# A change to a kernel

A Trainium2 kernel in raw Bass. Each change is traced through the code before it is run; then its result is given, and at the end why.

## The inputs

From the reference program:

~~~python
kernel_name = 'mk_vit_tower_d2_tok_img768_r4_2e6e39'
~~~

The reference program's inputs, by name, type and shape:

~~~text
x: float32 [32, 128, 192, 1]
L0_tok_dw_w: float32 [192, 1, 7, 1]
L0_tok_pw_w: float32 [192, 192]
L0_tok_pw_b: float32 [192]
L0_tok_ln_g: float32 [192]
L0_tok_ln_b: float32 [192]
L0_attn_e: float32 [2, 512, 192]
L0_attn_p: float32 [2, 512, 192]
L0_attn_ln_w: float32 [192]
L0_attn_W_qk: float32 [12, 192]
L0_attn_W_o: float32 [192, 2304]
L0_attn_wte: float32 [50257, 192]
L0_ffn_moe0_W1: float32 [192, 768]
L0_ffn_moe0_b1: float32 [768]
L0_ffn_moe0_W2: float32 [768, 192]
L0_ffn_moe0_b2: float32 [192]
L0_ffn_A1_W: float32 [5, 192, 768]
L0_ffn_A1_b: float32 [5, 768]
L0_ffn_A2_W: float32 [5, 768, 192]
L0_ffn_A2_b: float32 [5, 192]
L0_ffn_G_W: float32 [6, 192, 2]
L0_ffn_mids: int32 [64]
L1_attn_W_qkv: float32 [12, 16, 48]
L1_attn_b_qkv: float32 [12, 48]
L1_attn_W_out: float32 [192, 192]
L1_attn_b_out: float32 [192]
L1_ffn_in_weight: float32 [768, 192]
L1_ffn_in_bias: float32 [768]
L1_ffn_out_weight: float32 [768, 192]
~~~

## The kernel

This version passes the check below. Parts that the changes do not touch are left out, as marked.

~~~python
from contextlib import ExitStack
import concourse.bass as bass
from concourse import mybir
F32 = mybir.dt.float32
F32R = mybir.dt.float32r
ALU = mybir.AluOpType
ACT = mybir.ActivationFunctionType
AX = mybir.AxisListType
B, L, D = 32, 128, 192
DC = D // 2
TAPS, HALO = 7, 3
QUAD = 4
# ... lines 13 to 15 left out
H = 12
HG = 4
BANK = 512
# ... lines 19 to 24 left out
EPS_TOK, EPS_LN = 1e-6, 1e-5
# ... lines 26 to 31 left out
        for lo, hi, at in parts:
# ... lines 33 to 37 left out
FF_LOADS = 6
SCALE = float(D) ** -0.5
def f32(ap):
    return ap.bitcast(F32)
def mixing_phase(nc, io, keep):
    with ExitStack() as ctx:
        def sb(name, shape, dt=F32):
            return ctx.enter_context(nc.sbuf_tensor(name, shape, dt))
        def psum(name, shape, dt=F32):
            return ctx.enter_context(nc.psum_tensor(name, shape, dt))
        def sem(name):
            return ctx.enter_context(nc.semaphore(name))
        h, ident, nhalf, identr = keep["h"], keep["ident"], keep["nhalf"], keep["identr"]
# ... lines 51 to 58 left out
        wqk = sb("wqk", [DC, 2, H])
# ... lines 60 to 63 left out
        stats = sb("stats", [L, 2, 6])
# ... lines 65 to 71 left out
        xn = [sb(f"xn{q}", [L, 2 * D], F32R) for q in range(2)]
        xs = [sb(f"xs{q}", [L, 3, L], F32R) for q in range(2)]
        xt = [sb(f"xt{q}", [DC, 2, L]) for q in range(2)]
        ys = sb("ys", [DC, 2, H, L])
        nmax = sb("nmax", [L, 2, H])
        rsum = sb("rsum", [L, 2, H])
        rinv = sb("rinv", [L, 2, H])
        probs = sb("probs", [L, 2, H, L])
        probs_t = sb("probs_t", [L, H, L])
# ... lines 81 to 90 left out
        s_ps = psum("s_ps", [L, 3, BANK])
# ... lines 92 to 96 left out
        ff_in = sem("ff_in")
# ... lines 98 to 125 left out
        s_ready = sem("s_ready")
        maskr_ready = sem("maskr_ready")
        nmax_ready = sem("nmax_ready")
        exp_ready = sem("exp_ready")
        rinv_step = sem("rinv_step")
        rinv_ready = sem("rinv_ready")
        probs_ready = sem("probs_ready")
        pt_in_bank = sem("pt_in_bank")
        g_in_bank = sem("g_in_bank")
        pv_ready = sem("pv_ready")
        h_added = sem("h_added")
# ... lines 137 to 205 left out
            def normalise(k, q):
                pool.wait_ge(rinv_ready, k + 1)
                nc.gpsimd.tensor_tensor(probs[:, q], probs[:, q], rinv[:, q, :, None].to_broadcast([L, H, L]),
                                        ALU.mult).then_inc(probs_ready, 1)
# ... lines 210 to 239 left out
        def _(dve):
# ... lines 241 to 281 left out
            def take_xs(k, q):
                dve.wait_ge(xs_in_bank, k + 1)
                nc.vector.tensor_copy(xs[q][:].rearrange("p a b -> p (a b)"), ring[0][:, 0:3 * L]).then_inc(bank_free[0], 1)
# ... lines 285 to 288 left out
            def row_max(k, q, j):
                dve.wait_ge(s_ready, 3 * k + j + 1)
                nc.vector.tensor_reduce(nmax[:, q, HG * j:HG * j + HG], s_ps[:, j, :].rearrange("p (h l) -> p h l", l=L),
                                        AX.X, ALU.max, negate=True).then_inc(nmax_ready, 1)
            def inverse_sum(k, q):
                dve.wait_ge(exp_ready, 3 * k + 3)
                nc.vector.reciprocal(rinv[:, q, :], rsum[:, q, :]).then_inc(rinv_step, 1)
                dve.wait_ge(rinv_step, k + 1)
                nc.vector.tensor_scalar(rinv[:, q, :], rinv[:, q, :], nreg[:], None, ALU.mult).then_inc(rinv_ready, 1)
            def add_to_h(k):
                dve.wait_ge(pv_ready, k + 1)
                nc.vector.tensor_tensor(h[:, k, :], o_ps[:, 0:D], h[:, k, :], ALU.add).then_inc(h_added, 1)
# ... lines 301 to 361 left out
            def sum_heads(i):
                rows = 64 if i == 3 else L
# ... lines 364 to 400 left out
        def _(act):
# ... lines 402 to 411 left out
            def take_probs_t(k):
                for j in range(3):
                    act.wait_ge(pt_in_bank, k * 3 + (j + 1))
                    nc.scalar.activation(probs_t[:, HG * j:HG * j + HG, :].rearrange("p h l -> p (h l)"), ring[j][:],
                                         ACT.Copy).then_inc(bank_free[j], 1)
            def exps(k, q, j):
                act.wait_ge(nmax_ready, 3 * k + j + 1)
                for i in range(HG * j, HG * j + HG):
                    ins = nc.scalar.activation(probs[:, q, i, :], s_ps[:, j, L * (i % HG):L * (i % HG) + L],
                                               ACT.Exp, bias=nmax[:, q, i:i + 1], accum_out=rsum[:, q, i:i + 1])
                ins.then_inc(exp_ready, 1)
# ... lines 423 to 427 left out
            def tap0(run):
                lo, hi = conv_images(run)
                for c in range(2):
                    nc.scalar.activation(conv_part(run, c), x_pad[:, c, lo:hi, 0:L], ACT.Identity,
                                         scale=taps[:, c, 0:1]).then_inc(tap0_ready, 1)
# ... lines 433 to 472 left out
        def _(pe):
# ... lines 474 to 499 left out
            def scores(k, q):
# ... lines 501 to 514 left out
            def transpose_probs(k, q, used):
                pe.wait_ge(probs_ready, k + 1)
                for j in range(3):
                    wait_bank(j, used[j])
                    for i in range(HG):
                        ins = nc.tensor.transpose(ring[j][:, L * i:L * i + L], probs[:, q, HG * j + i, :], ident[:])
                    ins.then_inc(pt_in_bank, 1)
# ... lines 522 to 532 left out
            def attend(k, q):
                for j in range(H):
                    ins = nc.tensor.matmul(o_ps[:, 0:D], probs_t[:, j, :], g[q][:, D * j:D * j + D], start=(j == 0),
                                           stop=(j == H - 1))
                ins.then_inc(pv_ready, 1)
# ... lines 538 to 581 left out
            pe.wait_ge(h_added, 30)
# ... lines 583 to 585 left out
            pe.wait_ge(exp_ready, 3 * B)
# ... lines 587 to 595 left out
            pe.wait_ge(h_added, 31)
            attend(31, 1)
PAIR = 2
NPAIR = B // PAIR
NCLS = 6
NEXP = 5
HD = D // H
ROWS = 4
GR = H // ROWS
# ... lines 605 to 610 stand in the diff
        sp.dma_start(h[i:i + 1, lo:hi, :], res[B * q + lo:B * q + hi, t, :]).then_inc(stored, 16)
def feed_forward_phase(nc, io, keep, layer):
    with ExitStack() as ctx:
        def sb(name, shape, dt=F32):
            return ctx.enter_context(nc.sbuf_tensor(f"{name}_f{layer}", shape, dt))
        def psum(name, shape, dt=F32):
            return ctx.enter_context(nc.psum_tensor(f"{name}_f{layer}", shape, dt))
        def sem(name):
            return ctx.enter_context(nc.semaphore(f"{name}_f{layer}"))
        h, ident, nhalf, identr = keep["h"], keep["ident"], keep["nhalf"], keep["identr"]
        first = layer == 0
        T2 = PAIR * L
        raw1, raw2, b1, w1, w2 = keep["raw1"], keep["raw2"], keep["b1"], keep["w1"], keep["w2"]
        xf = sb("xf", [L, PAIR, D])
        xn = [sb(f"xn{q}", [L, PAIR, 2 * D], F32R) for q in range(2)]
        xs = [sb(f"xs{q}", [128, 3, T2], F32R) for q in range(2)]
# ... lines 627 to 629 left out
        stats = sb("stats", [L, PAIR, 6])
        mv = sb("mv", [L, 2, PAIR, 2])
        rstd = sb("rstd", [L, 2, PAIR])
        if first:
            b2, att = keep["b2"], keep["att"]
            Q, R = 3, 3 * B
# ... lines 636 to 659 left out
        rstd_ready = sem("rstd_ready")
# ... lines 661 to 663 left out
        x_in_bank = sem("x_in_bank")
# ... lines 665 to 668 left out
        g_lo = sem("g_lo")
        out_ready = sem("out_ready")
# ... lines 671 to 677 stand in the diff
            w_lo = sem("w_lo")
            w_pad = sem("w_pad")
# ... lines 680 to 686 stand in the diff
            c_rstd_ready = sem("c_rstd_ready")
            c_xf_ready = sem("c_xf_ready")
# ... lines 689 to 692 left out
            exp_ready = sem("exp_ready")
# ... lines 694 to 701 left out
        def _(sp):
            if first:
# ... lines 704 to 710 left out
                sp.dma_start(cls["gw"][:], io["gw"].rearrange("(c p) n -> p c n", c=2)).then_inc(cls_in, 16)
                for t in range(2):
# ... lines 713 to 734 stand in the diff
                sp.wait_ge(h_added, BREAK)
                store_class_tokens(sp, h, res, 0, BREAK * PAIR, res_stored)
                sp.wait_ge(res_stored, 16 * NCLS)
            else:
                out_v = io["out"].rearrange("b l d -> l b d")
                with sp.Fori(0, NPAIR) as u:
                    sp.wait_ge(h_added, u + 1)
                    sp.dma_start(out_v[:, bass.ds(u * PAIR, PAIR), :], h[:, bass.ds(u * PAIR, PAIR), :]).then_inc(stored, 16)
                sp.wait_ge(stored, 16 * NPAIR)
        @block.gpsimd
        def _(pool):
            def rstd_of(u, q):
                pool.wait_ge(stats_ready, u + 1)
                nc.gpsimd.tensor_tensor(rstd[:, q, :], mv[:, q, :, 1], nhalf[:].to_broadcast([L, PAIR]),
                                        ALU.pow).then_inc(rstd_ready, 1)
            def add_b2(u):
                pool.wait_ge(xf_ready, u * PAIR + PAIR)
                pair = bass.ds(u * PAIR, PAIR) if not isinstance(u, int) else slice(u * PAIR, u * PAIR + PAIR)
                nc.gpsimd.tensor_tensor(h[:, pair, :], h[:, pair, :], b2[:, None, :].to_broadcast([L, PAIR, D]),
                                        ALU.add).then_inc(b2_added, 1)
# ... lines 755 to 764 stand in the diff
            rstd_of(3, 1)
            rstd_of(4, 0)
            if first:
                add_b2(3)
                pool.wait_ge(c_var_ready, 1)
                nc.gpsimd.tensor_tensor(c_rstd[:], c_mv[:, :, 1], nhalf[0:R].to_broadcast([R, 2]),
                                        ALU.pow).then_inc(c_rstd_ready, 1)
# ... lines 772 to 782 left out
        def _(dve):
            def normalise(u, q):
                for i in range(PAIR):
                    nc.vector.bn_stats(stats[:, i], h[:, u * PAIR + i, :])
                    dve.drain()
                    ins = nc.vector.bn_aggr(mv[:, q, i], stats[:, i])
                ins.then_inc(stats_step, 1)
                dve.wait_ge(stats_step, u + 1)
                nc.vector.tensor_scalar(mv[:, q, :, 1], mv[:, q, :, 1], EPS_LN, None, ALU.add).then_inc(stats_ready, 1)
            def centre(u, q):
                dve.wait_ge(rstd_ready, u + 1)
                for i in range(PAIR):
                    nc.vector.tensor_scalar(xf[:, i, :], h[:, u * PAIR + i, :], mv[:, q, i, 0:1], rstd[:, q, i:i + 1],
                                            ALU.subtract, ALU.mult).then_inc(xf_ready, 1)
            def low_part(u, q):
                dve.wait_ge(xn_hi, u + 1)
                nc.vector.tensor_tensor(xn[q][:, :, D:2 * D], xf[:], f32(xn[q][:, :, 0:D]),
                                        ALU.subtract).then_inc(xn_lo, 1)
                dve.wait_ge(xn_lo, u + 1)
            def take_xs(u, q):
                for i in range(PAIR):
                    dve.wait_ge(x_in_bank, u * PAIR + (i + 1))
                    nc.vector.tensor_copy(xs[q][:, :, L * i:L * i + L],
                                          x_ps[i][:, 0:3 * L].rearrange("p (s l) -> p s l", l=L)).then_inc(xs_ready, 1)
# ... lines 807 to 810 left out
            def add_to_h(u):
                if first:
                    dve.wait_ge(b2_added, u + 1)
                dve.wait_ge(out_ready, u + 1)
                hp = h[:, bass.ds(u * PAIR, PAIR), :] if not isinstance(u, int) else h[:, u * PAIR:u * PAIR + PAIR, :]
                nc.vector.tensor_tensor(hp, out_ps[:, :, 0:D], hp, ALU.add).then_inc(half_added, 1)
                dve.wait_ge(half_added, u + 1)
                nc.vector.tensor_tensor(hp, out_ps[:, :, D:2 * D], hp, ALU.add).then_inc(h_added, 1)
# ... lines 819 to 833 left out
            def class_gates():
                dve.wait_ge(lg_in_bank, 1)
                for t in range(2):
                    for q in range(Q):
                        rows, i = slice(B * q, B * q + B), 2 * q + t
                        at = 2 * NCLS * t + 2 * i
# ... lines 840 to 890 left out
            if first:
                nc.vector.memset(f32(w1[64:128, 4, :]), 0.0).then_inc(w_pad, 1)
                dve.wait_ge(w_hi, 3)
                nc.vector.tensor_tensor(w1[:, 3, :], raw1[:, 0, :], f32(w1[:, 0, :]), ALU.subtract).then_inc(w_lo, 1)
                nc.vector.tensor_tensor(w1[0:64, 4, :], raw1[0:64, 1, :], f32(w1[0:64, 1, :]),
                                        ALU.subtract).then_inc(w_lo, 1)
# ... lines 897 to 900 left out
            if first:
                dve.wait_ge(w_hi, 4)
                nc.vector.tensor_tensor(w2[:, :, 1, :], raw2[:], f32(w2[:, :, 0, :]), ALU.subtract).then_inc(w_lo, 1)
# ... lines 904 to 908 left out
            if first:
                dve.wait_ge(tok_in, 16 * NCLS)
# ... lines 911 to 916 left out
            with dve.Fori(0, (BREAK - 2) // 2) as it:
                for q in range(2):
                    step(it * 2 + (2 + q), q, True, True, True, True, True)
            if first:
                dve.wait_ge(xt_in_bank, 1)
                nc.vector.tensor_copy(xt[:].rearrange("p c t r -> p (c t r)"), xt_ps).then_inc(xt_ready, 1)
                add_to_h(BREAK - 1)
                class_gates()
                dve.wait_ge(cls_in, 16 * (2 * NEXP + 7))
# ... lines 926 to 934 stand in the diff
            def high_part(u, q):
                act.wait_ge(xf_ready, u * PAIR + PAIR)
                nc.scalar.activation(xn[q][:, :, 0:D], xf[:], ACT.Copy).then_inc(xn_hi, 1)
            def gelu(u, q, i):
                act.wait_ge(hid_in_bank, u * 3 + (i + 1))
                if not (isinstance(u, int) and u == 0):
                    act.wait_ge(g_lo, u * 3 + (i - 2))
                for c in (2 * i, 2 * i + 1):
                    ins = nc.scalar.activation(gf[:, c, :], hid_ps[i][:, T2 * (c % 2):T2 * (c % 2) + T2], ACT.Gelu,
                                               bias=b1[:, c:c + 1])
# ... lines 945 to 947 left out
                nc.scalar.activation(gh[q][:, c], gf[:, c], ACT.Copy).then_inc(g_hi, 1)
# ... lines 949 to 956 left out
            def class_experts():
                act.wait_ge(lg_shifted, 1)
                nc.scalar.activation(ge[:], lg[:], ACT.Exp).then_inc(exp_ready, 1)
                for e in range(NEXP):
                    n = 2 * B if e < Q else R
                    for half in range(2):
                        act.wait_ge(c_hid_in_bank, 2 * e + half + 1)
# ... lines 964 to 995 left out
        def _(pe):
# ... lines 997 to 1005 left out
            def hidden(u, q):
                pe.wait_ge(xs_ready, u * PAIR + PAIR)
                for c in range(HJ):
                    bank, at = hid_ps[c // 2], T2 * (c % 2)
# ... lines 1010 to 1035 left out
            def transpose_classes():
                pe.wait_ge(c_xf_ready, 2)
                for t in range(2):
                    for c in range(2):
                        at = (2 * c + t) * R
# ... lines 1041 to 1046 left out
            def class_experts():
# ... lines 1048 to 1072 left out
                for t in range(2):
# ... lines 1074 to 1076 left out
                    for q in range(Q):
                        rows = slice(B * q, B * q + B)
# ... lines 1079 to 1111 left out
def attention_phase(nc, io, keep):
    with ExitStack() as ctx:
        def sb(name, shape, dt=F32):
            return ctx.enter_context(nc.sbuf_tensor(f"{name}_a", shape, dt))
        def psum(name, shape, dt=F32):
            return ctx.enter_context(nc.psum_tensor(f"{name}_a", shape, dt))
        def sem(name):
# ... lines 1119 to 1143 stand in the diff
        cls_stored = sem("cls_stored")
        STORED = B - 4 * PAIR
# ... lines 1146 to 1166 stand in the diff
            load_feed_forward(sp, io, keep, "ffn1", ff_in)
            sp.wait_ge(cls_stored, 16 * NCLS)
# ... lines 1169 to 1412 stand in the diff
            return ctx.enter_context(nc.sbuf_tensor(name, shape, dt))
        keep = {
            "h": sb("h", [L, B, D]),
            "ident": sb("ident", [L, L]),
            "identr": sb("identr", [L, L], F32R),
            "nhalf": sb("nhalf", [L, 1]),
            "raw1": sb("raw1", [128, 3, HID]),
            "raw2": sb("raw2", [128, HJ, D]),
            "b1": sb("b1", [128, HJ]),
            "b2": sb("b2", [L, D]),
        }
        mixing_phase(nc, io, keep)
# ... lines 1425 to 1435 stand in the diff
            def cls_sb(name, shape):
                return classes.enter_context(nc.sbuf_tensor(f"cls_{name}", shape, F32))
# ... lines 1438 to 1449 left out
def kernel(**inputs):
    import numpy as np
    import concourse.bacc as bacc
# ... lines 1453 to 1458 stand in the diff
        "pw_w": get("L0_tok_pw_w").T,
        "pw_b": get("L0_tok_pw_b")[None],
        "ln_g": get("L0_tok_ln_g")[None],
        "ln_b": get("L0_tok_ln_b")[None],
        "ln_w": get("L0_attn_ln_w")[None],
        "w_qk": get("L0_attn_W_qk").T,
        "w_o": get("L0_attn_W_o").reshape(D, H, D).transpose(2, 1, 0).reshape(D, H * D),
        "wte": get("L0_attn_wte"),
        "ffn0_w1": get("L0_ffn_moe0_W1"),
        "ffn0_b1": get("L0_ffn_moe0_b1").reshape(HJ, 128).T,
        "ffn0_w2": get("L0_ffn_moe0_W2"),
        "ffn0_b2": get("L0_ffn_moe0_b2")[None],
        "a1": get("L0_ffn_A1_W"),
        "a1b": get("L0_ffn_A1_b").reshape(NEXP, HJ, 128).transpose(2, 0, 1),
# ... lines 1473 to 1483 stand in the diff
        "ident": np.eye(L, dtype=np.float32),
        "mask": np.triu(np.full((L, L), -1e30, np.float32), 1),
        "nreg": (1.0 / np.arange(1, L + 1, dtype=np.float32))[:, None].astype(np.float32),
    }
    nc = bacc.Bacc("TRN2", target_bir_lowering=False, num_devices=1)
    io, arrays = {}, {}
# ... lines 1490 to 1492 left out
        io[name] = nc.dram_tensor(f"in_{name}", a.shape, mybir.dt.from_np(a.dtype), kind="ExternalInput").ap()
# ... lines 1494 to 1497 left out
~~~

## The check

Each version is built for the chip and then run in the instruction-level simulator with its race detector on. The run must end, and the outputs must be finite and agree with the reference within bounds. A version can fail by a data race, a semaphore race, a deadlock, NaN or inf, wrong values, a read of memory that it has not written, or a refusal by the build. The simulator fills memory that was never written with NaN and refuses most reads of bytes that still belong to an earlier tile.

## Change 1, to the kernel above

~~~diff
--- before.py
+++ after.py
@@ -605,6 +605,7 @@
 GF = ROWS * HD
 GROUP_STACK = (0, 0, 1)
 ONE = HD
+HROWS = GF + 1
 def store_class_tokens(sp, h, res, lo, hi, stored):
     for i in range(NCLS):
         q, t = i // 2, i % 2
@@ -671,7 +672,7 @@
         half_added = sem("half_added")
         h_added = sem("h_added")
         stored = sem("stored")
-        ATT_LOADS = 8 * ROWS + 2
+        ATT_LOADS = 4
         cls = keep["cls"] if first else None
         if first:
             w_hi = sem("w_hi")
@@ -680,7 +681,6 @@
             b2_added = sem("b2_added")
             tok_in = sem("tok_in")
             cls_in = sem("cls_in")
-            pads_set = sem("pads_set")
             att_in = sem("att_in")
             c_step = sem("c_step")
             c_var_ready = sem("c_var_ready")
@@ -713,22 +713,8 @@
                     sp.dma_start(cls["b_high"][:, t, :], io["a2b"][3 + t:4 + t].to_broadcast([3 * B, D])).then_inc(cls_in, 16)
                 for q in range(3):
                     sp.dma_start(cls["b_low"][B * q:B * q + B, :], io["a2b"][q:q + 1].to_broadcast([B, D])).then_inc(cls_in, 16)
-                sp.wait_ge(pads_set, 4)
-                w = io["w_qkv"].rearrange("(g p) d e -> p d g e", p=ROWS)
-                for p in range(ROWS):
-                    for at, groups in ((0, slice(0, 1)), (GF, slice(1, GR))):
-                        rows = slice(at + HD * p, at + HD * p + HD)
-                        for i in range(2):
-                            sp.dma_start(att["wqk"][rows, groups, i, 32 * p:32 * p + HD],
-                                         w[p][:, groups, HD * i:HD * i + HD]).then_inc(att_in, 16)
-                        sp.dma_start(att["wv"][rows, groups, HD * p:HD * p + HD],
-                                     w[p][:, groups, 2 * HD:3 * HD]).then_inc(att_in, 16)
-                    sp.dma_start(att["bqk"][32 * p:32 * p + HD], io["b_qk"][p]).then_inc(att_in, 16)
-                sp.dma_start(att["bv"][:], io["b_v"].to_broadcast([L, D])).then_inc(att_in, 16)
-                w = io["w_out"].rearrange("(g p d) e -> p d g e", p=ROWS, g=GR)
-                for p in range(ROWS):
-                    sp.dma_start(att["wo"][32 * p:32 * p + HD], w[p]).then_inc(att_in, 16)
-                sp.dma_start(att["wo"][ONE:ONE + 1, 0, :], io["b_out"]).then_inc(att_in, 16)
+                for key in ("wq", "wk", "wv", "wo"):
+                    sp.dma_start(att[key][:], io[f"att_{key}"]).then_inc(att_in, 16)
                 sp.wait_ge(att_in, 16 * ATT_LOADS)
                 sp.wait_ge(cls_in, 16 * (2 * NEXP + 7))
                 sp.wait_ge(res_ready, 1)
@@ -755,10 +741,6 @@
             for u in range(3):
                 rstd_of(u, u % 2)
             if first:
-                nc.gpsimd.memset(att["wqk"][:].rearrange("p g i m -> p (g i m)"), 0.0).then_inc(pads_set, 1)
-                nc.gpsimd.memset(att["wv"][:], 0.0).then_inc(pads_set, 1)
-                nc.gpsimd.memset(att["bqk"][:], 0.0).then_inc(pads_set, 1)
-                nc.gpsimd.memset(att["wo"][:], 0.0).then_inc(pads_set, 1)
                 pool.wait_ge(tok_in, 16 * NCLS)
                 for u in range(3):
                     add_b2(u)
@@ -926,9 +908,6 @@
                 class_results()
             for u in range(BREAK, NPAIR):
                 step(u, u % 2, False, u + 3 < NPAIR, u + 2 < NPAIR, u + 1 < NPAIR, not (first and u == BREAK))
-                if u == NPAIR - 3 and first:
-                    dve.wait_ge(att_in, 16 * ATT_LOADS)
-                    nc.vector.tensor_scalar(att["bqk"][:, :, 0:1], att["bqk"][:, :, 0:1], SCALE, None, ALU.mult)
             add_to_h(NPAIR - 1)
         @block.scalar
         def _(act):
@@ -1119,25 +1098,28 @@
             return ctx.enter_context(nc.semaphore(f"{name}_a"))
         h, ident, nhalf = keep["h"], keep["ident"], keep["nhalf"]
         att = keep["att"]
-        wqk, wv, bqk, bv, wo = att["wqk"], att["wv"], att["bqk"], att["bv"], att["wo"]
         raw1, raw2, w1, w2 = keep["raw1"], keep["raw2"], keep["w1"], keep["w2"]
+        GL = GR * L
+        XBUF, KBUF = 5, 3
         stats = sb("stats", [L, 6])
         mv = sb("mv", [L, 2, 2])
         rstd = sb("rstd", [L, 2])
-        xn = [sb(f"xn{q}", [L, D]) for q in range(2)]
-        xs = [sb(f"xs{q}", [128, 2, L]) for q in range(2)]
+        xp = [sb(f"xp{i}", [L, GR, ROWS, 32]) for i in range(XBUF)]
+        kt = [sb(f"kt{i}", [128, GR, L]) for i in range(KBUF)]
         qt = [sb(f"qt{q}", [128, GR, L]) for q in range(2)]
-        kt = [sb(f"kt{q}", [128, GR, L]) for q in range(2)]
-        v = [sb(f"v{q}", [L, GR, ROWS, 32]) for q in range(2)]
-        nmax = sb("nmax", [L, 2, ROWS, GR])
-        probs = sb("probs", [L, 2, ROWS * GR, L])
-        probs_t = sb("probs_t", [L, ROWS * GR, L])
-        rsum = sb("rsum", [L, 2, ROWS * GR])
-        rinv = sb("rinv", [L, 2, ROWS * GR])
+        qm = sb("qm", [128, GR, L])
+        nmax = sb("nmax", [L, GR, ROWS, 32])
+        probs_t = [sb(f"probs_t{q}", [L, ROWS, GL]) for q in range(2)]
+        ones = sb("ones", [L, 32])
+        rinv = sb("rinv", [128, GR, L])
         ot = sb("ot", [128, GR, L])
-        s_ps = psum("s_ps", [L, ROWS, BANK])
-        r_ps = [psum(f"r_ps{i}", [128, BANK]) for i in range(4)]
-        pads_set = sem("pads_set")
+        aqk = sb("aqk", [128, GR, 128])
+        mvo = sb("mvo", [128, GR, D])
+        bank = psum("bank", [128, 8, BANK])
+        O, SUM, X, Q, NEG, Y = range(6)
+        def groups(b):
+            return bank[:, b, 0:GL].rearrange("m (g l) -> m g l", g=GR)
+        set_up = sem("set_up")
         ff_in = sem("ff_in")
         w1_hi = sem("w1_hi")
         w2_hi = sem("w2_hi")
@@ -1146,21 +1128,28 @@
         aggr_step = sem("aggr_step")
         var_ready = sem("var_ready")
         rstd_ready = sem("rstd_ready")
-        xn_ready = sem("xn_ready")
+        xp_ready = sem("xp_ready")
         x_in_bank = sem("x_in_bank")
+        kt_ready = sem("kt_ready")
         q_in_bank = sem("q_in_bank")
-        k_in_bank = sem("k_in_bank")
-        v_in_bank = sem("v_in_bank")
+        qt_ready = sem("qt_ready")
         s_ready = sem("s_ready")
         nmax_ready = sem("nmax_ready")
+        nmax_in_bank = sem("nmax_in_bank")
+        qm_ready = sem("qm_ready")
+        st_ready = sem("st_ready")
         exp_ready = sem("exp_ready")
-        pt_in_bank = sem("pt_in_bank")
         o_in_bank = sem("o_in_bank")
         rinv_ready = sem("rinv_ready")
-        probs_ready = sem("probs_ready")
+        ot_ready = sem("ot_ready")
         y_in_bank = sem("y_in_bank")
-        r_free = [sem(f"r_free{i}") for i in range(4)]
+        h_added = sem("h_added")
+        aqk_in_bank = sem("aqk_in_bank")
+        mvo_in_bank = sem("mvo_in_bank")
+        aqk_ready = sem("aqk_ready")
+        mvo_ready = sem("mvo_ready")
         block = ctx.enter_context(nc.Block())
+        FIRST, LAST = -5, B + 1
         @block.sync
         def _(sp):
             store_class_tokens(sp, h, keep["cls_res"], STORED, B, cls_stored)
@@ -1169,244 +1158,199 @@
             sp.wait_ge(ff_in, 16 * FF_LOADS)
         @block.gpsimd
         def _(pool):
-            def rstd_of(k, q):
+            def rstd_of(k):
                 pool.wait_ge(var_ready, k + 1)
-                nc.gpsimd.tensor_tensor(rstd[:, q:q + 1], mv[:, q, 1:2], nhalf[:], ALU.pow).then_inc(rstd_ready, 1)
-            def normalise(k, q):
-                for half in range(2):
-                    heads = slice(H // 2 * half, H // 2 * half + H // 2)
-                    pool.wait_ge(rinv_ready, k * 2 + (half + 1))
-                    nc.gpsimd.tensor_tensor(probs[:, q, heads], probs[:, q, heads],
-                                            rinv[:, q, heads, None].to_broadcast([L, H // 2, L]),
-                                            ALU.mult).then_inc(probs_ready, 1)
-            rstd_of(0, 0)
-            rstd_of(1, 1)
-            with pool.Fori(0, (B - 2) // 2) as it:
-                for q in range(2):
-                    rstd_of(it * 2 + (2 + q), q)
-                    normalise(it * 2 + q, q)
-            normalise(B - 2, 0)
-            normalise(B - 1, 1)
+                nc.gpsimd.tensor_tensor(rstd[:, k % 2:k % 2 + 1], mv[:, k % 2, 1:2], nhalf[:],
+                                        ALU.pow).then_inc(rstd_ready, 1)
+            for i in range(XBUF):
+                nc.gpsimd.memset(xp[i][:], 0.0).then_inc(set_up, 1)
+                pool.wait_ge(set_up, 2 * i + 1)
+                nc.gpsimd.memset(xp[i][:, :, :, ONE], 1.0).then_inc(set_up, 1)
+            nc.gpsimd.memset(ones[:], 1.0).then_inc(set_up, 1)
+            nc.gpsimd.memset(nmax[:], 0.0).then_inc(set_up, 1)
+            for k in range(B):
+                rstd_of(k)
+                if k == B // 2 + 6:
+                    pool.wait_ge(w1_hi, 1)
+                    nc.gpsimd.tensor_tensor(w1[:, 3, :], raw1[:, 0, :], f32(w1[:, 0, :]), ALU.subtract)
+                if k == B // 2 + 8:
+                    nc.gpsimd.tensor_tensor(w1[0:64, 4, :], raw1[0:64, 1, :], f32(w1[0:64, 1, :]), ALU.subtract)
+                if k == B // 2 + 12:
+                    pool.wait_ge(w2_hi, 1)
+                    nc.gpsimd.tensor_tensor(w2[:, :, 1, :], raw2[:], f32(w2[:, :, 0, :]), ALU.subtract)
         @block.vector
         def _(dve):
-            def variance(k, q):
+            def row_max(k):
+                dve.wait_ge(s_ready, k + 1)
+                for p in range(ROWS):
+                    nc.vector.tensor_reduce(nmax[:, :, p, ONE], groups(p), AX.X, ALU.max,
+                                            negate=True).then_inc(nmax_ready, 1)
+            def add_to_h(k):
+                dve.wait_ge(y_in_bank, k + 1)
+                nc.vector.tensor_tensor(h[:, k, :], bank[:, Y, 0:D], h[:, k, :], ALU.add).then_inc(h_added, 1)
+            def variance(k):
                 nc.vector.bn_stats(stats[:], h[:, k, :])
                 dve.drain()
-                nc.vector.bn_aggr(mv[:, q], stats[:]).then_inc(aggr_step, 1)
+                nc.vector.bn_aggr(mv[:, k % 2], stats[:]).then_inc(aggr_step, 1)
                 dve.wait_ge(aggr_step, k + 1)
-                nc.vector.tensor_scalar(mv[:, q, 1:2], mv[:, q, 1:2], EPS_LN, None, ALU.add).then_inc(var_ready, 1)
-            def centre(k, q):
+                nc.vector.tensor_scalar(mv[:, k % 2, 1:2], mv[:, k % 2, 1:2], EPS_LN, None, ALU.add).then_inc(var_ready, 1)
+            def subtract_max(k):
+                dve.wait_ge(nmax_in_bank, k + 1)
+                nc.vector.tensor_tensor(qm[:], groups(NEG), qt[k % 2][:], ALU.add).then_inc(qm_ready, 1)
+            def divide(k):
+                dve.wait_ge(o_in_bank, k + 1)
+                nc.vector.reciprocal(rinv[:], groups(SUM)).then_inc(rinv_ready, 1)
+                dve.wait_ge(rinv_ready, k + 1)
+                nc.vector.tensor_tensor(ot[:], groups(O), rinv[:], ALU.mult).then_inc(ot_ready, 1)
+            def centre(k):
                 dve.wait_ge(rstd_ready, k + 1)
-                nc.vector.tensor_scalar(xn[q][:], h[:, k, :], mv[:, q, 0:1], rstd[:, q:q + 1], ALU.subtract,
-                                        ALU.mult).then_inc(xn_ready, 1)
-            def take_xs(k, q):
-                dve.wait_ge(x_in_bank, k + 1)
-                nc.vector.tensor_copy(xs[q][:].rearrange("p g l -> p (g l)"), r_ps[0][:, 0:2 * L]).then_inc(r_free[0], 1)
-            def take_qk(k, q):
-                dve.wait_ge(q_in_bank, k + 1)
-                nc.vector.scalar_tensor_tensor(qt[q][:], r_ps[1][:, 0:GR * L].rearrange("p (g l) -> p g l", g=GR), SCALE,
-                                               bqk[:, :, 0:1].to_broadcast([128, GR, L]), ALU.mult,
-                                               ALU.add).then_inc(r_free[1], 1)
-                dve.wait_ge(k_in_bank, k + 1)
-                nc.vector.tensor_tensor(kt[q][:], r_ps[2][:, 0:GR * L].rearrange("p (g l) -> p g l", g=GR),
-                                        bqk[:, :, 1:2].to_broadcast([128, GR, L]), ALU.add).then_inc(r_free[2], 1)
-            def take_v(k, q):
-                dve.wait_ge(v_in_bank, k + 1)
-                nc.vector.tensor_tensor(v[q][:].rearrange("l g p d -> l (g p) d")[:, :, 0:HD],
-                                        r_ps[0][:, 0:D].rearrange("l (i d) -> l i d", i=H),
-                                        bv[:].rearrange("l (i d) -> l i d", i=H), ALU.add).then_inc(r_free[0], 1)
-            def row_max(k, q, half):
-                dve.wait_ge(s_ready, k * 2 + (half + 1))
-                nc.vector.tensor_reduce(nmax[:, q, 2 * half:2 * half + 2, :],
-                                        s_ps[:, 2 * half:2 * half + 2, 0:GR * L].rearrange(
-                                            "l p (g m) -> l p g m", g=GR),
-                                        AX.X, ALU.max, negate=True).then_inc(nmax_ready, 1)
-            def take_probs_t(k):
-                dve.wait_ge(pt_in_bank, k * 3 + 1)
-                nc.vector.tensor_copy(probs_t[:, 0:4, :].rearrange("t i l -> t (i l)"), r_ps[0][:]).then_inc(r_free[0], 1)
-            def inverse_sum(k, q, half):
-                heads = slice(H // 2 * half, H // 2 * half + H // 2)
-                dve.wait_ge(exp_ready, k * 2 + (half + 1))
-                nc.vector.reciprocal(rinv[:, q, heads], rsum[:, q, heads]).then_inc(rinv_ready, 1)
-            def add_to_h(k):
-                dve.wait_ge(y_in_bank, k + 1)
-                nc.vector.tensor_tensor(h[:, k, :], r_ps[3][:, 0:D], h[:, k, :], ALU.add).then_inc(r_free[3], 1)
-            def step(k, q, main, ahead2, ahead1, back1, back2):
-                if ahead2:
-                    variance(k + 2, q)
-                if main:
-                    row_max(k, q, 0)
-                if ahead1:
-                    take_xs(k + 1, 1 - q)
-                if ahead2:
-                    centre(k + 2, q)
-                if main:
-                    row_max(k, q, 1)
-                    inverse_sum(k, q, 0)
-                    take_v(k, q)
-                if ahead1:
-                    take_qk(k + 1, 1 - q)
-                if back2:
-                    add_to_h(k - 2)
-                if main:
-                    inverse_sum(k, q, 1)
-                if back1:
-                    take_probs_t(k - 1)
-            for q in range(2):
-                nc.vector.memset(v[q][:], 0.0).then_inc(pads_set, 1)
-            for k in range(2):
-                variance(k, k)
-                centre(k, k)
-            dve.wait_ge(pads_set, 2)
-            take_xs(0, 0)
-            take_qk(0, 0)
-            step(0, 0, True, True, True, False, False)
-            step(1, 1, True, True, True, True, False)
-            dve.wait_ge(cls_stored, 16 * NCLS)
-            with dve.Fori(0, (B - 4) // 2) as it:
-                for q in range(2):
-                    step(it * 2 + (2 + q), q, True, True, True, True, True)
-            step(B - 2, 0, True, False, True, True, True)
-            step(B - 1, 1, True, False, False, True, True)
-            dve.wait_ge(w1_hi, 1)
-            nc.vector.tensor_tensor(w1[:, 3, :], raw1[:, 0, :], f32(w1[:, 0, :]), ALU.subtract)
-            nc.vector.tensor_tensor(w1[0:64, 4, :], raw1[0:64, 1, :], f32(w1[0:64, 1, :]), ALU.subtract)
-            step(B, 0, False, False, False, True, True)
-            dve.wait_ge(w2_hi, 1)
-            nc.vector.tensor_tensor(w2[:, :, 1, :], raw2[:], f32(w2[:, :, 0, :]), ALU.subtract)
-            step(B + 1, 1, False, False, False, False, True)
+                q = k % 2
+                nc.vector.tensor_scalar(xp[k % XBUF][:].rearrange("l g p d -> l (g p) d")[:, :, 0:HD],
+                                        h[:, k, :].rearrange("l (i d) -> l i d", i=H), mv[:, q, 0:1], rstd[:, q:q + 1],
+                                        ALU.subtract, ALU.mult).then_inc(xp_ready, 1)
+            for t in range(FIRST, LAST):
+                if 0 <= t + 1 < B:
+                    row_max(t + 1)
+                if t + 5 == STORED:
+                    dve.wait_ge(cls_stored, 16 * NCLS)
+                if 0 <= t + 5 < B:
+                    variance(t + 5)
+                if t == FIRST:
+                    dve.wait_ge(set_up, 2 * XBUF + 2)
+                if 0 <= t - 1 < B:
+                    divide(t - 1)
+                if 0 <= t + 4 < B:
+                    centre(t + 4)
+                if 0 <= t + 1 < B:
+                    subtract_max(t + 1)
+                if 0 <= t - 1 < B:
+                    add_to_h(t - 1)
         @block.scalar
         def _(act):
-            def exps(k, q, half):
-                act.wait_ge(nmax_ready, k * 2 + (half + 1))
-                for p in (2 * half, 2 * half + 1):
-                    for g in range(GR):
-                        ins = nc.scalar.activation(probs[:, q, GR * p + g, :], s_ps[:, p, L * g:L * g + L], ACT.Exp,
-                                                   bias=nmax[:, q, p, g:g + 1],
-                                                   accum_out=rsum[:, q, GR * p + g:GR * p + g + 1])
-                ins.then_inc(exp_ready, 1)
-            def take_probs_t(k, i):
-                act.wait_ge(pt_in_bank, k * 3 + (i + 1))
-                nc.scalar.activation(probs_t[:, 4 * i:4 * i + 4, :].rearrange("t i l -> t (i l)"), r_ps[i][:],
-                                     ACT.Copy).then_inc(r_free[i], 1)
-            def take_o(k):
-                act.wait_ge(o_in_bank, k + 1)
-                nc.scalar.activation(ot[:].rearrange("p g l -> p (g l)"), r_ps[3][:, 0:GR * L], ACT.Identity,
-                                     bias=ident[:, ONE:ONE + 1]).then_inc(r_free[3], 1)
-            def step(k, q, main, back1, back2):
-                if main:
-                    exps(k, q, 0)
-                if back2:
-                    take_o(k - 2)
-                if main:
-                    exps(k, q, 1)
-                if back1:
-                    take_probs_t(k - 1, 1)
-                    take_probs_t(k - 1, 2)
-            step(0, 0, True, False, False)
-            step(1, 1, True, True, False)
-            with act.Fori(0, (B - 4) // 2) as it:
-                for q in range(2):
-                    step(it * 2 + (2 + q), q, True, True, True)
-            step(B - 2, 0, True, True, True)
-            step(B - 1, 1, True, True, True)
-            act.wait_ge(ff_in, 16 * FF_LOADS)
-            nc.scalar.activation(w1[:, 0:3, :], raw1[:], ACT.Copy).then_inc(w1_hi, 1)
-            step(B, 0, False, True, True)
-            nc.scalar.activation(w2[:, :, 0, :], raw2[:], ACT.Copy).then_inc(w2_hi, 1)
-            step(B + 1, 1, False, False, True)
+            def take_kt(k):
+                act.wait_ge(x_in_bank, k + 1)
+                nc.scalar.activation(kt[k % KBUF][:], groups(X), ACT.Copy).then_inc(kt_ready, 1)
+            def take_qt(k):
+                act.wait_ge(q_in_bank, k + 1)
+                nc.scalar.activation(qt[k % 2][:], groups(Q), ACT.Copy).then_inc(qt_ready, 1)
+            def exps(k):
+                act.wait_ge(st_ready, k + 1)
+                for p in range(ROWS):
+                    nc.scalar.activation(probs_t[k % 2][:, p, :], bank[:, ROWS + p, 0:GL], ACT.Exp).then_inc(exp_ready, 1)
+            act.wait_ge(aqk_in_bank, 1)
+            nc.scalar.activation(aqk[:], bank[:, 0:GR, 0:128], ACT.Copy, scale=SCALE).then_inc(aqk_ready, 1)
+            act.wait_ge(mvo_in_bank, 1)
+            nc.scalar.activation(mvo[:], bank[:, ROWS:ROWS + GR, 0:D], ACT.Copy).then_inc(mvo_ready, 1)
+            for t in range(FIRST, LAST):
+                if 0 <= t < B:
+                    exps(t)
+                if 0 <= t + 3 < B:
+                    take_kt(t + 3)
+                if 0 <= t + 2 < B:
+                    take_qt(t + 2)
+                if t == B // 2:
+                    act.wait_ge(ff_in, 16 * FF_LOADS)
+                    nc.scalar.activation(w1[:, 0:3, :], raw1[:], ACT.Copy).then_inc(w1_hi, 1)
+                if t == B // 2 + 4:
+                    nc.scalar.activation(w2[:, :, 0, :], raw2[:], ACT.Copy).then_inc(w2_hi, 1)
         @block.tensor
         def _(pe):
-            def wait_free(i, n):
-                if not (isinstance(n, int) and n <= 0):
-                    pe.wait_ge(r_free[i], n)
-            def transpose_x(k, q, used):
-                pe.wait_ge(xn_ready, k + 1)
-                wait_free(0, used)
-                for i in range(2):
-                    ins = nc.tensor.transpose(r_ps[0][:, L * i:L * i + L], xn[q][:, GF * i:GF * i + 128], ident[:])
-                ins.then_inc(x_in_bank, 1)
-            def project_qk(k, q, used_qk):
-                for i, ready in ((0, q_in_bank), (1, k_in_bank)):
-                    wait_free(1 + i, used_qk)
-                    for g in range(GR):
-                        ins = nc.tensor.matmul(r_ps[1 + i][:, L * g:L * g + L], wqk[:, g, i, :],
-                                               xs[q][:, GROUP_STACK[g], :], start=True, stop=True)
-                    ins.then_inc(ready, 1)
-            def project_v(k, q, used):
-                wait_free(0, used)
-                nc.tensor.matmul(r_ps[0][:, 0:2 * GF], xs[q][:, 0, :], wv[:, 0:2, :].rearrange("f g e -> f (g e)"),
-                                 start=True, stop=True)
-                nc.tensor.matmul(r_ps[0][:, 2 * GF:D], xs[q][:, 1, :], wv[:, 2, :], start=True,
-                                 stop=True).then_inc(v_in_bank, 1)
-            def scores(k, q, half):
-                if not (isinstance(k, int) and k == 0):
-                    pe.wait_ge(exp_ready, k * 2 + (half - 1))
+            def fold_weights():
                 for g in range(GR):
-                    for p in (2 * half, 2 * half + 1):
-                        rows = slice(32 * p, 32 * p + HD)
-                        ins = nc.tensor.matmul(s_ps[:, p, L * g:L * g + L], qt[q][rows, g, :], kt[q][rows, g, :],
-                                               start=True, stop=True)
-                ins.then_inc(s_ready, 1)
-            def transpose_probs(k, q, used):
-                for i in range(3):
-                    if i < 2:
-                        pe.wait_ge(probs_ready, k * 2 + (i + 1))
-                    wait_free(i, used[i])
-                    for j in range(4):
-                        ins = nc.tensor.transpose(r_ps[i][:, L * j:L * j + L], probs[:, q, 4 * i + j, :], ident[:])
-                    ins.then_inc(pt_in_bank, 1)
-            def attend(k, q, used_o):
-                wait_free(3, used_o)
+                    ins = nc.tensor.matmul(bank[:, g, 0:128], att["wq"][:, g, :], att["wk"][:, g, :], start=True,
+                                           stop=True)
+                ins.then_inc(aqk_in_bank, 1)
+                for g in range(GR):
+                    ins = nc.tensor.matmul(bank[:, ROWS + g, 0:D], att["wv"][:, g, :], att["wo"][:, g, :], start=True,
+                                           stop=True)
+                ins.then_inc(mvo_in_bank, 1)
+            def scores(k):
+                pe.wait_ge(qt_ready, k + 1)
+                pe.wait_ge(kt_ready, min(k + 2, B))
+                if k >= 3:
+                    pe.wait_ge(ot_ready, k - 2)
                 for g in range(GR):
                     for p in range(ROWS):
-                        ins = nc.tensor.matmul(r_ps[3][32 * p:32 * p + 32, L * g:L * g + L], v[q][:, g, p, :],
-                                               probs_t[:, GR * p + g, :], start=True, stop=True)
+                        rows = slice(32 * p, 32 * p + 32)
+                        ins = nc.tensor.matmul(bank[:, p, L * g:L * g + L], qt[k % 2][rows, g, :],
+                                               kt[k % KBUF][rows, g, :], start=True, stop=True)
+                ins.then_inc(s_ready, 1)
+            def scores_t(k):
+                pe.wait_ge(qm_ready, k + 1)
+                if k >= 2:
+                    pe.wait_ge(h_added, k - 1)
+                if k > 0:
+                    pe.wait_ge(exp_ready, ROWS * k)
+                for g in range(GR):
+                    for p in range(ROWS):
+                        rows = slice(32 * p, 32 * p + 32)
+                        ins = nc.tensor.matmul(bank[:, ROWS + p, L * g:L * g + L], kt[k % KBUF][rows, g, :],
+                                               qm[rows, g, :], start=True, stop=True)
+                ins.then_inc(st_ready, 1)
+            def attend(k, scored):
+                pe.wait_ge(exp_ready, ROWS * (k + 1))
+                pe.wait_ge(nmax_ready, ROWS * (scored - 1) + 1)
+                for g in range(GR):
+                    for p in range(ROWS):
+                        nc.tensor.matmul(bank[32 * p:32 * p + 32, O, L * g:L * g + L], xp[k % XBUF][:, g, p, :],
+                                         probs_t[k % 2][:, p, L * g:L * g + L], start=True, stop=True)
+                pe.wait_ge(nmax_ready, ROWS * (scored - 1) + 2)
+                for p in range(ROWS):
+                    ins = nc.tensor.matmul(bank[32 * p:32 * p + 32, SUM, 0:GL], ones[:], probs_t[k % 2][:, p, :],
+                                           start=True, stop=True)
                 ins.then_inc(o_in_bank, 1)
-            def project_out(k, used):
-                wait_free(3, used)
+            def transpose_x(k, scored):
+                if k == 0:
+                    pe.wait_ge(aqk_ready, 1)
+                pe.wait_ge(xp_ready, k + 1)
+                if scored > 0:
+                    pe.wait_ge(nmax_ready, ROWS * (scored - 1) + 3)
+                if k > 0:
+                    pe.wait_ge(kt_ready, k)
                 for g in range(GR):
-                    ins = nc.tensor.matmul(r_ps[3][:, 0:D], ot[:, g, :], wo[:, g, :], start=(g == 0), stop=(g == GR - 1))
+                    ins = nc.tensor.transpose(groups(X)[:, g], xp[k % XBUF][:, g].rearrange("l p d -> l (p d)"), ident[:])
+                ins.then_inc(x_in_bank, 1)
+            def project_q(k, scored):
+                pe.wait_ge(kt_ready, k + 1)
+                if k > 0:
+                    pe.wait_ge(qt_ready, k)
+                if scored > 0:
+                    pe.wait_ge(nmax_ready, ROWS * scored)
+                for g in range(GR):
+                    ins = nc.tensor.matmul(groups(Q)[:, g], aqk[:, g, :], kt[k % KBUF][:, g, :], start=True, stop=True)
+                ins.then_inc(q_in_bank, 1)
+            def transpose_nmax(k, weighted):
+                pe.wait_ge(nmax_ready, ROWS * (k + 1))
+                if k == 0:
+                    pe.wait_ge(mvo_ready, 1)
+                if weighted > 0:
+                    pe.wait_ge(exp_ready, ROWS * (weighted - 1) + 1)
+                for g in range(GR):
+                    ins = nc.tensor.transpose(groups(NEG)[:, g], nmax[:, g].rearrange("l p d -> l (p d)"), ident[:])
+                ins.then_inc(nmax_in_bank, 1)
+            def project_out(k, weighted):
+                pe.wait_ge(ot_ready, k + 1)
+                pe.wait_ge(exp_ready, ROWS * (weighted - 1) + 2)
+                for g in range(GR):
+                    ins = nc.tensor.matmul(bank[:, Y, 0:D], ot[:, g, :], mvo[:, g, :], start=(g == 0), stop=(g == GR - 1))
                 ins.then_inc(y_in_bank, 1)
-            def step(k, q, main, ahead1, back1, back2, r0, r12, r3):
-                if main:
-                    last_qk = r12 - 1 if back2 else r12
-                    pe.wait_ge(r_free[1], last_qk)
-                    pe.wait_ge(r_free[2], last_qk)
-                    scores(k, q, 0)
-                if back2:
-                    pe.wait_ge(r_free[0], r0)
-                    pe.wait_ge(r_free[1], r12)
-                    pe.wait_ge(r_free[2], r12)
-                    attend(k - 2, q, r3)
-                if ahead1:
-                    transpose_x(k + 1, 1 - q, r0)
-                    r0 = r0 + 1
-                if main:
-                    scores(k, q, 1)
-                    project_v(k, q, r0)
-                    r0 = r0 + 1
-                if ahead1:
-                    project_qk(k + 1, 1 - q, r12)
-                    r12 = r12 + 1
-                if back2:
-                    project_out(k - 2, r3 + 1)
-                if back1:
-                    transpose_probs(k - 1, 1 - q, (r0, r12, r12))
-            transpose_x(0, 0, 0)
-            pe.wait_ge(r_free[0], 1)
-            project_qk(0, 0, 0)
-            step(0, 0, True, True, False, False, 1, 1, 0)
-            for k in range(1, 4):
-                step(k, k % 2, True, True, True, k > 1, 3 * k, 2 * k, 2 * k - 4)
-            with pe.Fori(0, (B - 6) // 2) as it:
-                for q in range(2):
-                    step(it * 2 + (4 + q), q, True, True, True, True, it * 6 + (12 + 3 * q), it * 4 + (8 + 2 * q),
-                         it * 4 + (4 + 2 * q))
-            step(B - 2, 0, True, True, True, True, 3 * B - 6, 2 * B - 4, 2 * B - 8)
-            step(B - 1, 1, True, False, True, True, 3 * B - 3, 2 * B - 2, 2 * B - 6)
-            step(B, 0, False, False, True, True, 3 * B - 1, 2 * B - 1, 2 * B - 4)
-            step(B + 1, 1, False, False, False, True, 3 * B, 2 * B, 2 * B - 2)
+            fold_weights()
+            for t in range(FIRST, LAST):
+                scored, weighted = min(max(t + 2, 0), B), min(max(t + 1, 0), B)
+                if 0 <= t + 1 < B:
+                    scores(t + 1)
+                if 0 <= t < B:
+                    scores_t(t)
+                if 0 <= t - 1 < B:
+                    attend(t - 1, scored)
+                if 0 <= t + 3 < B:
+                    transpose_x(t + 3, scored)
+                if 0 <= t + 2 < B:
+                    project_q(t + 2, scored)
+                if 0 <= t + 1 < B:
+                    transpose_nmax(t + 1, weighted)
+                if 0 <= t - 1 < B:
+                    project_out(t - 1, weighted)
 def program(nc, io):
     with ExitStack() as ctx:
         def sb(name, shape, dt=F32):
@@ -1425,11 +1369,10 @@
         keep["w1"] = sb("w1", [128, 5, HID], F32R)
         keep["w2"] = sb("w2", [128, HJ, 2, D], F32R)
         keep["att"] = {
-            "wqk": sb("wqk_a", [2 * GF, GR, 2, 128]),
-            "wv": sb("wv_a", [2 * GF, GR, GF]),
-            "bqk": sb("bqk_a", [128, GR, 2]),
-            "bv": sb("bv_a", [L, D]),
-            "wo": sb("wo_a", [128, GR, D]),
+            "wq": sb("wq_a", [HROWS, GR, 128]),
+            "wk": sb("wk_a", [HROWS, GR, 128]),
+            "wv": sb("wv_a", [HROWS, GR, 128]),
+            "wo": sb("wo_a", [HROWS, GR, D]),
         }
         keep["cls_res"] = sb("cls_res", [3 * B, 2, D])
         with ExitStack() as classes:
@@ -1453,6 +1396,18 @@
     from concourse.bass_utils import run_bass_kernel_spmd
     def get(name):
         return np.asarray(inputs[name])
+    qkv = np.concatenate([get("L1_attn_W_qkv"), get("L1_attn_b_qkv")[:, None, :]], axis=1).reshape(H, HD + 1, 3, HD)
+    def spread(w, one):
+        out = np.zeros((ROWS, HD, GR, ROWS, 32), np.float32)
+        w = w.reshape(GR, ROWS, HD + 1, HD)
+        for p in range(ROWS):
+            out[p, :, :, p, 0:HD + 1] = w[:, p].transpose(2, 0, 1)
+        last = np.zeros((1, GR, 128), np.float32)
+        last[0, 0, ONE] = one
+        return np.concatenate([out.reshape(GF, GR, 128), last])
+    w_out = np.zeros((HROWS, GR, D), np.float32)
+    w_out[0:GF] = get("L1_attn_W_out").reshape(GR, GF, D).transpose(1, 0, 2)
+    w_out[GF, 0] = get("L1_attn_b_out")
     data = {
         "x": get("x")[..., 0].transpose(2, 0, 1),
         "dw_w": get("L0_tok_dw_w")[:, 0, :, 0],
@@ -1473,11 +1428,10 @@
         "a2": get("L0_ffn_A2_W"),
         "a2b": get("L0_ffn_A2_b"),
         "gw": get("L0_ffn_G_W").transpose(1, 0, 2).reshape(D, 2 * NCLS),
-        "w_qkv": get("L1_attn_W_qkv"),
-        "b_qk": get("L1_attn_b_qkv")[:, 0:2 * HD].reshape(GR, ROWS, 2, HD).transpose(1, 3, 0, 2),
-        "b_v": get("L1_attn_b_qkv")[:, 2 * HD:].reshape(1, D),
-        "w_out": get("L1_attn_W_out"),
-        "b_out": get("L1_attn_b_out")[None],
+        "att_wq": spread(qkv[:, :, 0], 0.0),
+        "att_wk": spread(qkv[:, :, 1], 0.0),
+        "att_wv": spread(qkv[:, :, 2], 1.0),
+        "att_wo": w_out,
         "ffn1_w1": get("L1_ffn_in_weight").T,
         "ffn1_b1": get("L1_ffn_in_bias").reshape(HJ, 128).T,
         "ffn1_w2": get("L1_ffn_out_weight"),
~~~

### Trace

1. Hunks in order.
 - `HROWS = GF + 1` = 65.
 - First feed-forward: `ATT_LOADS` 34 to 4, `pads_set` and four Pool memsets gone, four DMAs to `att[wq,wk,wv,wo]`, the DVE scaling of `bqk` gone.
 - Attention declarations: one PSUM tensor `bank` of 8 banks, roles O=0, SUM=1, X=2, Q=3, NEG=4, Y=5; scores in 0-3, transposed scores in 4-7; new SBUF rings.
 - New semaphores and all four compute programs, unrolled over t = -5..32.
 - `keep["att"]` reshaped; the host builds `att_*`.

2. Loads. Four DMAs add 64 to `att_in`; `sp.wait_ge(att_in, 16 * ATT_LOADS)` waits for 64. Host arrays are [65,3,128] three times and [65,3,192], equal to the tiles, and every byte is written, so the lost pad memsets leave no NaN. The removed `bqk` scaling reappears as `scale=SCALE` on `aqk`.

3. Is the folded algebra right? In `spread`, `w[:, p].transpose(2, 0, 1)` is [16,3,17] and fits `out[p, :, :, p, 0:17]`; the 17th column is the bias, at slot ONE=16. `fold_weights` gives aqk = Wq^T Wk with K=65. `project_q` gives Wk^T Wq x, and its product with x_m is q·k, biases included and both scaled by SCALE. `wv` row 64 holds 1 at g=0, column 16; `wo` row 64, g=0 holds `b_out`. `ot` row 32p+16 is sum/sum = 1, so both V bias and output bias enter once. Heads are g*4+p on both sides, as the old `(g p)` had it.

4. Softmax. `nmax` is zero except slot ONE; its transpose puts -max(l) in row 32p+16. `qm` adds it to `qt`; `kt` row 32p+16 is 1. Thus `scores_t` yields s(l,m)-max(l) with m on partitions, and `attend` contracts over m. The `ones` matmul fills 32 rows with the sum, so `rinv` is defined on all 128 partitions. This closes.

5. Initial bytes. Pool makes 2*5+2 = 12 `set_up` increments; DVE waits for 12 at t=-5, before centre(0) at t=-4. The inner wait `2 * i + 1` needs every increment issued so far. `centre` leaves columns 16-31 alone, so 1 and zeros persist. `nmax` and `ones` precede the twelfth increment; PE reaches them through `xp_ready`.

6. Do scores(t+1) overwrite banks 0-3 early? At t=2, k=3: `ot_ready` 1 means divide(0) has read banks 0 and 1; `kt_ready` 5 means take_kt(4), bank 2's last reader; `qt_ready` 4 means take_qt(3), bank 3's. At t=15, k=16: 14, 18 and 17, again the t-1 readers. At t=30, k=31: `min(33, 32)` = 32, reachable. Row maxima of the previous image were awaited by project_q's `ROWS * scored`. Closed.

7. scores_t(t) into 4-7. At t=16: `qm_ready` 17 frees bank 4, `h_added` 15 means add_to_h(14) and frees bank 5, `exp_ready` 64 frees the earlier exponent reads. At t=0 the fold's banks 4-6 are covered by `mvo_ready` in transpose_nmax(0). `aqk_ready` before transpose_x(0) covers 0-2.

8. Bank reuse later in a trip, t=16, scored=18, weighted=17. attend(15): `nmax_ready` 69 and 70 are row maxima p=0 and p=1 of image 17, banks 0 and 1. transpose_x: 71, bank 2. project_q: 72, bank 3. transpose_nmax: `exp_ready` 65, bank 4. project_out: 66, bank 5. ScalarE and VectorE queues are in order.

9. Tail suspicion: at t=31 and 32 no scores run, so what frees O and SUM? project_out(29) at t=30 waits `ot_ready` 30, hence divide(29); project_out(30) likewise waits 31 before attend(31). Bank 5 at t=32: scores_t, which carried the `h_added` wait, is absent. project_out(31) waits `ot_ready` 32; divide(31) follows add_to_h(30) on DVE, with a reciprocal and a wait on it between them. The bank read is therefore finished.

10. SBUF rings. centre(t+4) refills xp slot (t-1)%5 after divide(t-1) has seen attend(t-1) finish. take_kt(t+3) refills slot t%3 after transpose_x(t+3), behind scores_t(t) on PE. take_qt(t+2) refills qt[t%2]: project_q(t+2) stands behind scores_t(t), whose `qm_ready` t+1 means subtract_max(t) has read it. The single `qm` is rewritten after transpose_nmax(t+1), behind scores_t(t). `probs_t[t%2]` is rewritten after scores_t(t), behind attend(t-2). `ot` is rewritten after attend(t), behind project_out(t-1). `rstd` and `mv` alternate and variance(t+5) follows centre(t+3) on DVE, which had awaited Pool's read.

11. Row tiles. Score matmuls with K=32 run concurrently, and the Trainium skill's PSUM page warns that different row tiles may not write one bank together. Here row tile p writes only bank p, or 4+p, so each has its own. `attend` and SUM use column tiles on disjoint quadrants, which that page allows. DVE's one-PSUM-input limit, same page: `groups(NEG)+qt`, `groups(O)*rinv` and `bank Y + h` each have one.

12. Deadlock at a general t. DVE row_max(t+1) needs PE scores(t+1), which needs only results of trip t-1 on ACT and DVE. divide(t-1) needs row_max(t+1), already earlier on DVE, and exps(t-1). subtract_max(t+1) needs transpose_nmax(t+1), whose inputs are exps(t) and row_max(t+1). No cycle. Pool at k=22 waits for `w1_hi` from ACT trip 16, and at k=28 for `w2_hi` from trip 20; variance(22) itself belongs to DVE trip 17, and trip 20 needs only centres through image 23.

13. Class rows. `STORED` is 24; DVE waits for `cls_stored` at t=19, before variance(24), the first touch of images the DMA writes.

14. Space and legality. `att` shrinks from 6936 to 6912 bytes a partition. The phase grows from 31520 to 36224 bytes, aside from the unchanged `stats`, `mv`, `rstd` and `ot`, a few KiB; the printed resident tensors are about 72 KiB, far from 208 KiB. PSUM is exactly 8 banks, as before. Pool touches SBUF only. The Pool subtraction into F32R tiles and Pool's 4-D memsets are new there; the Trainium skill states no bar to either.

15. Every bank handover has a matching wait, including the shortened tail. The riskiest access is project_out(31) on bank 5, closed by `ot_ready` 32 behind add_to_h(30). What remains is a builder rule on the new Pool operands. The forecast is a pass.

Verdict before the run: it passes the check (chance of passing: 85 in 100).

### Result

The version passed the check. It also gave the right result on a Trainium2 chip.

## Why change 1 passed

A near version failed with a data race:

~~~text
PsumBankConflict: PSUM bank conflict (core 0): PE WRITE(bank_a) and the earlier Activation READ(bank_a) both use PSUM bank 2, partitions 0-31, and nothing orders them: the earlier instruction is Activation instruction #953 and engine PE is only synchronized with Activation instructions through #952.
Prior Instruction I-8209 : ACT Activation wait:S[aqk_in_bank_a]>=1 out=[dt.float32@aqk_a_set:[[384, 128], [1, 384]]] in=[dt.float32@bank_a_set:[[4096, 128], [512, 3], [1, 128]], 0, 0.07216878364870322, 0] func=ActivationFunctionType.Copy  update:S[aqk_ready_a]++1
[cut]
~~~

From that version to this one:

~~~diff
--- before.py
+++ after.py
@@ -1169,17 +1169,14 @@
             nc.gpsimd.memset(ones[:], 1.0).then_inc(set_up, 1)
             nc.gpsimd.memset(nmax[:], 0.0).then_inc(set_up, 1)
-            for k in range(B // 2):
+            for k in range(B):
                 rstd_of(k)
-            pool.wait_ge(w1_hi, 1)
-            nc.gpsimd.tensor_tensor(w1[:, 3, :], raw1[:, 0, :], f32(w1[:, 0, :]), ALU.subtract)
-            for k in range(B // 2, B // 2 + 4):
-                rstd_of(k)
-            nc.gpsimd.tensor_tensor(w1[0:64, 4, :], raw1[0:64, 1, :], f32(w1[0:64, 1, :]), ALU.subtract)
-            for k in range(B // 2 + 4, B - 4):
-                rstd_of(k)
-            pool.wait_ge(w2_hi, 1)
-            nc.gpsimd.tensor_tensor(w2[:, :, 1, :], raw2[:], f32(w2[:, :, 0, :]), ALU.subtract)
-            for k in range(B - 4, B):
-                rstd_of(k)
+                if k == B // 2 + 6:
+                    pool.wait_ge(w1_hi, 1)
+                    nc.gpsimd.tensor_tensor(w1[:, 3, :], raw1[:, 0, :], f32(w1[:, 0, :]), ALU.subtract)
+                if k == B // 2 + 8:
+                    nc.gpsimd.tensor_tensor(w1[0:64, 4, :], raw1[0:64, 1, :], f32(w1[0:64, 1, :]), ALU.subtract)
+                if k == B // 2 + 12:
+                    pool.wait_ge(w2_hi, 1)
+                    nc.gpsimd.tensor_tensor(w2[:, :, 1, :], raw2[:], f32(w2[:, :, 0, :]), ALU.subtract)
         @block.vector
         def _(dve):
@@ -1304,4 +1301,6 @@
                 ins.then_inc(o_in_bank, 1)
             def transpose_x(k, scored):
+                if k == 0:
+                    pe.wait_ge(aqk_ready, 1)
                 pe.wait_ge(xp_ready, k + 1)
                 if scored > 0:
@@ -1313,6 +1312,4 @@
                 ins.then_inc(x_in_bank, 1)
             def project_q(k, scored):
-                if k == 0:
-                    pe.wait_ge(aqk_ready, 1)
                 pe.wait_ge(kt_ready, k + 1)
                 if k > 0:
~~~

The easiest place to break is the handover of the weight fold's banks to the pipeline. `fold_weights` writes `bank[:, g, 0:128]` for g = 0 to 2, and ScalarE reads all three with `nc.scalar.activation(aqk[:], bank[:, 0:GR, 0:128], ...)`. Bank 2 is also `X`. Its next writer is `transpose_x(0)` in trip t = -3, one trip before `project_q(0)` in t = -2. The wait on `xp_ready` there concerns DVE's `xp`, not that ScalarE read.

In this version `if k == 0: pe.wait_ge(aqk_ready, 1)` stands at the top of `transpose_x`. PE therefore writes bank 2 only after the read has finished, and its later writes to banks 0 and 1 inherit the order.

The near version had the same wait in `project_q`, behind the transpose. Its message names exactly this: a PE write against an Activation read of PSUM bank 2, the read being I-8209, which waits on `aqk_in_bank_a`, takes three banks and raises `aqk_ready_a`. PE was synchronized only through #952, one instruction short.

The rule is that two engines' accesses to one bank and quadrant must be ordered. It comes from the message, and the Trainium skill's PSUM page states it for the chip. The near version on a chip was not run; this version was correct there.

The trace in hindsight. The forecast was right. Step 7 decided it: "`aqk_ready` before transpose_x(0) covers 0-2" is the line whose misplacement failed the near version.

Step 1 is false in "all four compute programs, unrolled over t = -5..32": three are. Pool runs `for k in range(B)`, k = 0 to 31.

The resident total in step 14 rests on the left-out values of `HID` and `HJ`. Its legality remark on the Pool operands rested on finding no bar; the build and both runs settle that doubt. The pass also bears out the tail of step 9, where `ot_ready` 32 stands in for the absent `h_added` wait. The message names no second fault, but by the printed code the Pool hunk of the diff removes one. The near version's Pool waited for `w1_hi` before `rstd_of(16)`, while ScalarE raises it in trip 16 behind `exps(16)`, which needs `rstd_of(16)`: a deadlock that the race report came before. Step 12 checked the moved waits.

To carry over. When a setup computation borrows PSUM banks that a pipeline then reuses, find the pipeline's first writer of each borrowed bank in issue order, and check that the wait on the setup's reader stands before that write rather than before the first use of the setup's result.
